# Two-layer transformer tower with token embedding, attention, gated experts and routing

A Trainium2 kernel in raw Bass, and a series of changes to it. Each change is traced through the code, then its result is given.

The sync queue loads `x` in chunks together with the packed weights, and the tensor engine sums 37 column-pair matmuls and a bias into `bank[0]` to embed 5 tokens for each of 128 samples. ScalarE applies the Gelu, evacuates transposes from `bank[1]` and `bank[2]` into `aT`, and computes inverse deviations through `Ln` and `Exp`. VectorE and GpSimd share the attention, gating and mixing products, and the tensor engine returns for each projection, including the `fc1` and `fc2` layers and the final expert routing. The eight PSUM banks are named by hand and reused from stage to stage, and `keep_warm` fills idle time with matmuls into `bank[7]`. Every order between engines comes from counted semaphores.

## The inputs

The reference program's inputs, by name, type and shape:

~~~text
x: float32 [128, 1, 84, 84]
L0_tok_weight: float32 [1600, 64]
L0_tok_bias: float32 [64]
L0_attn_Wq: float32 [64, 64]
L0_attn_Wk: float32 [64, 64]
L0_attn_Wv: float32 [64, 64]
L0_ffn_hl_w: float32 [4, 16, 64]
L0_ffn_hl_b: float32 [4, 16]
L0_ffn_wq: float32 [4, 4, 16, 16]
L0_ffn_wk: float32 [4, 16, 16]
L0_ffn_wv: float32 [4, 16, 16]
L0_ffn_gate_w: float32 [4, 4, 64]
L0_ffn_gate_b: float32 [4, 4]
L0_ffn_ln_g: float32 [16]
L0_ffn_ln_b: float32 [16]
L0_ffn_fc1_w: float32 [16, 16]
L0_ffn_fc1_b: float32 [16]
L0_ffn_fc2_w: float32 [16, 16]
L0_ffn_fc2_b: float32 [16]
L0_ffn_fnorm_g: float32 [16]
L0_ffn_fnorm_b: float32 [16]
L0_ffn_fgate_w: float32 [4, 64]
L1_attn_Wq: float32 [64, 64]
L1_attn_bq: float32 [64]
L1_attn_Wk: float32 [64, 64]
L1_attn_bk: float32 [64]
L1_attn_Wv: float32 [64, 64]
L1_attn_bv: float32 [64]
L1_attn_Wo: float32 [64, 64]
L1_attn_bo: float32 [64]
L1_ffn_W1: float32 [64, 256]
L1_ffn_b1: float32 [256]
L1_ffn_Wg: float32 [256, 8]
L1_ffn_bg: float32 [8]
L1_ffn_Wd: float32 [8, 256, 64]
L1_ffn_bd: float32 [8, 64]
~~~

## The kernel

This version passes the check below. Parts that the changes do not touch are left out, as marked.

~~~python
import concourse.bass as bass
from concourse import mybir
from contextlib import ExitStack
B, S, D = 128, 5, 64
PH, PW, SW = 64, 25, 12
PAIRS = (SW * (S - 1) + PW + 1) // 2
STEPS = SW // 2
NH, DH, NE = 4, 16, 4
NC = NE * NH
HID, E = 256, 8
KC = HID // 128
EPS, EPS_FFN = 1e-5, 1e-8
S0 = 3
S1 = S - S0
XCHUNKS = [(0, 2), (2, 6), (6, 12), (12, 18), (18, 24), (24, 30), (30, PAIRS)]
WSPLIT = D + 2 * 2 * D
def table(*entries):
    at, found = 0, {}
    for name, count in entries:
        found[name] = (at, count)
        at += count
    return found, at
TOKB, N_TOKB = table(("tok_b", S * D), ("ones", 128))
WA, N_WA = table(("q", D), ("k", D), ("v", D), ("centre", D))
WB, N_WB = table(("hl_t", D + 1), ("hl", D), ("bd_v", D), ("bd_vt", D), ("bd_g", NE * NC), ("bd_q", NE * D),
                 ("bd_k", D), ("fc1", D), ("fc2", D), ("ln_g", 1), ("ln_b", 1), ("fn_g", 1), ("fn_b", 1),
                 ("fg_block", NH * NH), ("fg_t", NH))
WC, N_WC = table(("q", D), ("k", D), ("bk", 1), ("bq", 1), ("v", D), ("bv", 1), ("o_t", D), ("bo", D),
                 ("ones", 128), ("w1", HID))
ROWS, N_ROWS = table(("wg", KC * E), ("gate_b", NC), ("bg", E), ("first", E), ("ln_g", D), ("ln_b", D),
                     ("fn_g", D), ("fn_b", D))
def vit_tower_kernel(nc: bass.Bass, x: bass.AP, w_tok: bass.AP, tokb: bass.AP, ident_in: bass.AP, wa: bass.AP,
# ... lines 33 to 35 left out
    ALU = mybir.AluOpType
    ACT = mybir.ActivationFunctionType
    X = mybir.AxisListType.X
    ctx = ExitStack()
    with ctx:
        def sb(name, shape, dt=fp32):
            return ctx.enter_context(nc.sbuf_tensor(name, shape, dt))
        def sem(name):
            return ctx.enter_context(nc.semaphore(name))
        x_sb = sb("x_sb", [128, PAIRS, B])
        wt_sb = sb("wt_sb", [128, D + STEPS * 2 * D])
        tokb_sb = sb("tokb_sb", [1, N_TOKB])
        ident = sb("ident", [128, 128])
        wa_sb = sb("wa_sb", [D, N_WA])
        wb_sb = sb("wb_sb", [D + 1, N_WB])
# ... lines 51 to 56 left out
        a0_t1 = sb("a0_t1", [D, D])
        a0_u = sb("a0_u", [D, D])
        a0_w = sb("a0_w", [D, 2 * D])
        f_r = sb("f_r", [D, D + NE * NC + NE * D])
        wf = sb("wf", [D + 1, 2 * D + NE * NC + NE * D])
        a1_t1 = sb("a1_t1", [D, D])
        a1_u = sb("a1_u", [D, D])
        a1_y = sb("a1_y", [D, D + 2])
        a1_w = sb("a1_w", [D, 2 * D + 2])
        a1_c = sb("a1_c", [B, 1 + D])
        fgw = sb("fgw", [D, NH * NH])
        fgc = sb("fgc", [B, NH])
        idle = sb("idle", [128, 512], bf16)
        h = sb("h", [B, S, D])
        hb = sb("hb", [B, S, D])
        st = sb("st", [B, S, 6])
        ag = sb("ag", [B, S, 2])
        lnv = sb("lnv", [B, S])
        rstd = sb("rstd", [B, S])
        rr = sb("rr", [B, S, S])
        ab = sb("ab", [B, S])
        ab2 = sb("ab2", [B, S])
        abst = sb("abst", [B, S, S])
        xc = sb("xc", [B, S, D])
        xa = sb("xa", [B, S, D])
        aT = sb("aT", [D + 1, S, B])
        q_hi = sb("q_hi", [B, S1, D])
        v_sb = sb("v_sb", [B, S, D])
# ... lines 85 to 92 left out
        FW = 2 * D + NE * NC
# ... lines 94 to 150 left out
        bank = [ctx.enter_context(nc.psum_tensor(f"bank{i}", [128, 512], fp32)) for i in range(8)]
        def part(tile, tab, name, n=None):
            a, c = tab[name]
            return tile[0:n, a:a + c] if n else tile[:, a:a + c]
# ... lines 155 to 226 left out
        def over(ap, n, at):
            shape = list(ap.shape)
            return ap.unsqueeze(at).broadcast_to(shape[:at] + [n] + shape[at:])
        LO, HI = slice(0, S0), slice(S0, S)
        def gate_products(engine, s):
            n = s + 1
            pe4 = fp[:, s, 0:n, :].rearrange("b t (e n) -> b (t e) n", n=NH)
            g4 = sxv[:, 0:n, 2 * D:FW].rearrange("b t (e f n) -> b t e f n", e=NE, n=NH)
            o = gprod[s][:, :, :, :].rearrange("b t e (f n) -> b (t e) f n", n=NH)
            last = None
            for t in range(n):
                last = engine.tensor_tensor(o[:, t * NE:(t + 1) * NE, :, :], g4[:, t, :, :, :],
                                            over(pe4[:, t * NE:(t + 1) * NE, :], NE, 2), ALU.mult)
            return last
        def mixed_products(engine, t):
            return engine.tensor_tensor(mixp[:, t:S, 1 + t, :].rearrange("b s (n d) -> b s n d", n=NH),
                                        over(sxv[:, t, D:2 * D].rearrange("b (n d) -> b n d", n=NH), S - t, 1),
                                        over(pc[:, t:S, t, :], DH, 3), ALU.mult)
        @block.sync
        def _(sp):
            def load_x(m):
                a, b = XCHUNKS[m]
                sp.dma_start(x_sb[:, a:b, :], x[:, a:b, :]).then_inc(x_in[m], 16)
            sp.dma_start(wt_sb[:, 0:WSPLIT], w_tok[:, 0:WSPLIT]).then_inc(wt_in[0], 16)
            load_x(0)
            sp.dma_start(wt_sb[:, WSPLIT:], w_tok[:, WSPLIT:]).then_inc(wt_in[1], 16)
            load_x(1)
            load_x(2)
            sp.dma_start(wa_sb[:, :], wa).then_inc(wa_in, 16)
            for m in range(3, len(XCHUNKS)):
                load_x(m)
            sp.dma_start(ident[:, :], ident_in).then_inc(ident_in_s, 16)
            sp.dma_start(tokb_sb[:, :], tokb).then_inc(tokb_in, 16)
            sp.dma_start(wb_sb[:, :], wb).then_inc(wb_in, 16)
            sp.dma_start(wc_sb[:, :], wc).then_inc(wc_in, 16)
            sp.dma_start(rows_sb[:, :], rows).then_inc(rows_in, 16)
            sp.dma_start(onehot_sb[:, :, :], onehot).then_inc(onehot_in, 16)
            sp.dma_start(gate_rows_sb[:, :, :], gate_rows).then_inc(gate_rows_in, 16)
            sp.dma_start(bd_sb[:, :], bd).then_inc(bd_in, 16)
            sp.dma_start(wd_sb[:, :, :], wd).then_inc(wd_in, 16)
            sp.wait_ge(fin_ready, 1)
            sp.dma_start(out, fin[:, :, :]).then_inc(out_done, 16)
            sp.wait_ge(out_done, 16)
        @block.gpsimd
        def _(pool):
            G = nc.gpsimd
            MUL = ALU.mult
            def attention(k, src):
                pool.wait_ge(h_ready, 2 * k - 1)
                pool.wait_ge(q_hi_ready, k)
                for s in range(S1):
                    last = G.tensor_tensor(prod[:, S0 + s, :, :], over(q_hi[:, s, :], S, 1), src[:, :, :], MUL)
                last.then_inc(sprod_hi, 1)
                if k == 2:
                    G.tensor_tensor(hb[:, :, :], h[:, :, :], over(a1_c[:, 1:1 + D], S, 1), ALU.add).then_inc(hb_ready, 1)
                pool.wait_ge(v_ready, k)
                pool.wait_ge(p_ready, k)
                for s in range(S0, S):
                    last = G.tensor_tensor(pvp[:, s, :, :], v_sb[:, :, :], over(p[:, s, :], D, 2), MUL)
                last.then_inc(pvp_hi, 1)
            attention(1, h)
            pool.wait_ge(sxv_act, 2)
            pool.wait_ge(sxv_dve, 1)
            for i, s in enumerate((4, 3)):
                n = s + 1
                pool.wait_ge(fq_ready, i + 1)
                G.tensor_tensor(fprod[s][:, :, :].rearrange("b t (e c) -> b t e c", e=NE),
                                over(fq_hi[:, s - S0, :].rearrange("b (e c) -> b e c", e=NE), n, 1),
                                over(sxv[:, 0:n, 0:D], NE, 2), MUL).then_inc(fprod_ready, 1)
            pool.wait_ge(fp_ready, 1)
            for s in (4, 3):
                gate_products(G, s).then_inc(gprod_ready, 1)
            pool.wait_ge(pc_ready, 1)
            for t in (2, 3, 4):
                last = mixed_products(G, t)
            last.then_inc(mixp_ready, 1)
            attention(2, h)
        @block.tensor
        def _(pe):
            def mm(o, lhsT, rhs, start=True, stop=True, **k):
                return nc.tensor.matmul(o, lhsT, rhs, start=start, stop=stop, **k)
            def keep_warm(n):
                for _ in range(n):
                    mm(bank[7][:, :], idle[:, 0:128], idle[:, :])
            def turn(k, src, wait_lo, n_lo, wait_hi, n_hi, hi_first=False):
                for lo in ((False, True) if hi_first else (True, False)):
                    pe.wait_ge(*((wait_lo, n_lo) if lo else (wait_hi, n_hi)))
                    for s in range(S)[LO if lo else HI]:
                        o = bank[1][0:D, s * B:(s + 1) * B] if lo else bank[2][0:D, (s - S0) * B:(s - S0 + 1) * B]
                        last = nc.tensor.transpose(o, src[:, s, :], ident[:, :])
                    last.then_inc(turned_lo if lo else turned_hi, 1)
            def attention(k, w, extra):
                pe.wait_ge(aT_hi, [0, 1, 5][k])
                for s in range(S0, S):
                    last = mm(bank[4][:, (s - S0) * D:(s - S0 + 1) * D], aT[0:D, s, :], w[:, 0:D])
                last.then_inc(q_hi_mm, 1)
                pe.wait_ge(aT_lo, [0, 1, 5][k])
                for s in range(S0):
                    last = mm(bank[3][:, s * D:(s + 1) * D], aT[0:D, s, :], w[:, 0:D])
                last.then_inc(q_lo_mm, 1)
                n = D + extra
                for s in range(S):
                    last = mm(bank[5][:, s * n:(s + 1) * n], aT[0:D, s, :], w[:, D:D + n])
                last.then_inc(v_mm, 1)
            pe.wait_ge(idle_ready, 1)
            keep_warm(7)
            h_ps = bank[0]
            centre = part(wa_sb, WA, "centre")
            pe.wait_ge(wt_in[0], 16)
            chunk = {a: m for m, (a, _) in enumerate(XCHUNKS)}
            for q in range(PAIRS):
                m, j = divmod(q, STEPS)
                if q in chunk:
                    pe.wait_ge(x_in[chunk[q]], 16)
                if q == 2:
                    pe.wait_ge(wt_in[1], 16)
                lo = m - 2 if j == 0 else m - 1
                w0 = 0 if j == 0 else D + 2 * D * j
                if lo < 0:
                    w0 -= lo * D
                    lo = 0
                hi = min(m, S - 1)
                mm(h_ps[:, lo * D:(hi + 1) * D], x_sb[:, q, :], wt_sb[:, w0:w0 + (hi + 1 - lo) * D],
                   start=(q == 0), stop=False, skip_group_check=True)
                if q == 18:
                    pe.wait_ge(wa_in, 16)
                    mm(bank[3][0:D, 0:D], part(wa_sb, WA, "q"), part(wa_sb, WA, "k")).then_inc(prep_mm, 1)
                if q == 24:
                    pe.wait_ge(prep_cp, 1)
                    mm(bank[3][0:D, 0:D], a0_t1[:, :], centre).then_inc(prep_mm, 1)
                if q == 30:
                    pe.wait_ge(prep_cp, 2)
                    mm(bank[3][0:D, 0:D], a0_u[:, :], centre)
                    mm(bank[3][0:D, D:2 * D], centre, part(wa_sb, WA, "v")).then_inc(prep_mm, 1)
            pe.wait_ge(tokb_in, 16)
            mm(h_ps[:, 0:S * D], part(tokb_sb, TOKB, "ones"), part(tokb_sb, TOKB, "tok_b"), start=False,
               skip_group_check=True).then_inc(tok_done, 1)
            keep_warm(3)
            pe.wait_ge(ident_in_s, 16)
            turn(1, h, h_ready, 1, h_ready, 1, hi_first=True)
            keep_warm(2)
            pe.wait_ge(prep_cp, 3)
            attention(1, a0_w, 0)
            pe.wait_ge(wb_in, 16)
            mm(bank[6][0:D, 0:NE * NC], part(wb_sb, WB, "bd_vt", D), part(wb_sb, WB, "bd_g", D))
            for e in range(NE):
                a = WB["bd_q"][0] + e * D
                last = mm(bank[6][0:D, NE * NC + e * D:NE * NC + (e + 1) * D], wb_sb[0:D, a:a + D],
                          part(wb_sb, WB, "bd_k", D))
            last.then_inc(prep_mm, 1)
            pe.wait_ge(wc_in, 16)
            c_q, c_k = part(wc_sb, WC, "q", D), part(wc_sb, WC, "k", D)
            c_bk, c_bq = part(wc_sb, WC, "bk", D), part(wc_sb, WC, "bq", D)
            mm(bank[0][0:D, 0:D], c_q, c_k)
            mm(bank[0][0:D, D:2 * D], part(wc_sb, WC, "v", D), part(wc_sb, WC, "o_t", D))
            mm(bank[0][0:D, 2 * D:2 * D + 1], c_q, c_bk)
            mm(bank[0][0:D, 2 * D + 1:2 * D + 2], c_k, c_bq)
            mm(bank[0][:, 192:193], c_bq.broadcast_to([D, B]), c_bk)
            mm(bank[0][:, 193:193 + D], part(wc_sb, WC, "bv", D).broadcast_to([D, B]), part(wc_sb, WC, "o_t", D),
               stop=False)
            mm(bank[0][:, 193:193 + D], part(wc_sb, WC, "ones", 1), part(wc_sb, WC, "bo", 1), start=False)
            mm(bank[0][:, 300:300 + NH], part(wb_sb, WB, "fn_b", D).broadcast_to([D, B]),
               part(wb_sb, WB, "fg_t", D)).then_inc(prep_mm, 1)
            keep_warm(8)
            pe.wait_ge(prep_cp, 4)
            mm(bank[6][0:D + 1, 0:D + NE * NC + NE * D], part(wb_sb, WB, "hl_t", D), f_r[:, :]).then_inc(prep_mm, 1)
            pe.wait_ge(prep_cp, 5)
            mm(bank[0][0:D, 0:D], a1_t1[:, :], centre)
            mm(bank[0][0:D, D:2 * D + 2], centre, a1_y[:, :]).then_inc(prep_mm, 1)
            keep_warm(8)
            pe.wait_ge(prep_cp, 7)
            mm(bank[0][0:D, 0:D], a1_u[:, :], centre).then_inc(prep_mm, 1)
            keep_warm(14)
            turn(2, xa, xa_lo, 1, xa_hi, 1)
            keep_warm(1)
            pe.wait_ge(prep_cp, 6)
            pe.wait_ge(aT_lo, 2)
            for s in range(S):
                if s == S0:
                    pe.wait_ge(aT_hi, 2)
                last = mm(bank[3 + s // 2][:, (s % 2) * FW:(s % 2 + 1) * FW], aT[:, s, :], wf[:, 0:FW])
                if s in (1, 3, 4):
                    last.then_inc(sxv_mm, 1)
            for s, o in ((4, bank[6][:, 0:NE * D]), (0, bank[0][:, 0:NE * D]), (1, bank[0][:, NE * D:2 * NE * D]),
                         (3, bank[1][:, 0:NE * D]), (2, bank[2][:, 0:NE * D])):
                if s == 0:
                    pe.wait_ge(prep_cp, 8)
                mm(o, aT[:, s, :], wf[:, FW:]).then_inc(fq_mm, 1)
            pe.wait_ge(sxv_act, 2)
            pe.wait_ge(sxv_dve, 1)
            pe.wait_ge(onehot_in, 16)
            for n in range(NH):
                last = mm(bank[5][:, n * S * DH:(n + 1) * S * DH], onehot_sb[:, n, :],
                          sxv[0:NH, :, n * DH:(n + 1) * DH])
            last.then_inc(resid_mm, 1)
            pe.wait_ge(pads_ready, 1)
            mm(bank[4][0:1, 0:1], pads[:, :], ones_col[:, :]).then_inc(pads_mm, 1)
            keep_warm(12)
            xh_s = xh[:, :, :].rearrange("b (s n) d -> b s (n d)", n=NH)
            turn(3, xh_s, xa_lo, 2, xa_lo, 2)
            keep_warm(1)
            fc1, fc2 = part(wb_sb, WB, "fc1"), part(wb_sb, WB, "fc2")
            pe.wait_ge(aT_lo, 3)
            mm(bank[3][0:D, 0:S0 * B], fc1, aT[:, LO, :]).then_inc(fc1_ready, 1)
            pe.wait_ge(aT_hi, 3)
            mm(bank[4][0:D, 0:S1 * B], fc1, aT[:, HI, :]).then_inc(fc1_ready, 1)
            for s in range(S):
                if s in (0, S0):
                    pe.wait_ge(hT_ready, 1 if s == 0 else 2)
                mm(bank[5][:, s * D:(s + 1) * D], aT[0:D, s, :], ident[0:D, 0:D], stop=False)
                last = mm(bank[5][:, s * D:(s + 1) * D], hT[:, s, :], fc2, start=False)
            last.then_inc(fc2_ready, 1)
            keep_warm(4)
            yc_s = yc[:, :, :].rearrange("b (s n) d -> b s (n d)", n=NH)
            turn(4, yc_s, yc_ready, 1, yc_ready, 1)
            keep_warm(1)
            pe.wait_ge(aT_lo, 4)
            for s in range(S):
                if s == S0:
                    pe.wait_ge(aT_hi, 4)
                last = mm(bank[0][:, s * NC:(s + 1) * NC], aT[0:D, s, :], fgw[:, :])
            last.then_inc(fgl_mm, 1)
            keep_warm(16)
            turn(5, h, h_ready, 3, h_ready, 3, hi_first=True)
            keep_warm(2)
            attention(2, a1_w, 2)
            keep_warm(40)
            turn(6, xa, xa_lo, 3, xa_hi, 2)
            keep_warm(1)
            w1 = WC["w1"][0]
            pe.wait_ge(aT_lo, 6)
            for c in range(KC):
                mm(bank[3 + c][:, 0:S0 * B], wc_sb[:, w1 + c * 128:w1 + (c + 1) * 128], aT[:, LO, :]).then_inc(w1_ready, 1)
            pe.wait_ge(aT_hi, 6)
            for c in range(KC):
                mm(bank[5 + c][:, 0:S1 * B], wc_sb[:, w1 + c * 128:w1 + (c + 1) * 128], aT[:, HI, :]).then_inc(w1_ready, 1)
            pe.wait_ge(rows_in, 16)
            wg = ROWS["wg"][0]
            for s in range(S):
                if s in (0, S0):
                    pe.wait_ge(gT_ready, 2 if s == 0 else 4)
                for c in range(KC):
                    last = mm(bank[0][:, s * E:(s + 1) * E], gT[:, c, s, :], rows_sb[:, wg + c * E:wg + (c + 1) * E],
# ... lines 470 to 472 left out
            for s in range(S):
# ... lines 474 to 476 left out
                if s == 2:
                    pe.wait_ge(wsel_ready, 1)
                    nc.tensor.transpose(bank[6][0:S * E, 320:320 + B], wsel[:, :, :].rearrange("b s e -> b (s e)"),
                                        ident[:, :]).then_inc(wsel_turned, 1)
                if s == 3:
                    pe.wait_ge(wselT_ready, 1)
                    pe.wait_ge(bd_in, 16)
                    mm(bank[7][:, 0:S * D], ident[:, :], h[:, :, :], stop=False)
                    mm(bank[7][:, 0:S * D], wselT[:, :], bd_sb[:, :], start=False).then_inc(base_ready, 1)
        @block.scalar
        def _(act):
            A = nc.scalar
            steps = [0]
            def inverse_std(k, out_, tmp, var, scale, eps):
                act.wait_ge(var_ready, k)
                A.activation(tmp, var, ACT.Ln, bias=eps[:, :], scale=scale).then_inc(act_step, 1)
                steps[0] += 1
                act.wait_ge(act_step, steps[0])
                A.activation(out_, tmp, ACT.Exp, scale=-0.5).then_inc(rstd_ready, 1)
            def evacuate(lo, k, g=None, b=None):
                act.wait_ge(turned_lo if lo else turned_hi, k)
                n = S0 if lo else S1
                src = bank[1 if lo else 2][0:D, 0:n * B].rearrange("d (s b) -> d s b", b=B)
                dst = aT[0:D, LO if lo else HI, :]
                if g is None:
                    A.copy(dst, src).then_inc(aT_lo if lo else aT_hi, 1)
                else:
                    A.activation(dst, src, ACT.Identity, scale=g, bias=b).then_inc(aT_lo if lo else aT_hi, 1)
            def exponent(k, out_, in_, scale=1.0):
                act.wait_ge(sc_ready, k)
                A.activation(out_, in_, ACT.Exp, scale=scale).then_inc(exp_ready, 1)
            def attention(k, k_var, extra):
                evacuate(False, [0, 1, 5][k])
                evacuate(True, [0, 1, 5][k])
                act.wait_ge(q_hi_mm, k)
                A.copy(q_hi[:, :, :], bank[4][:, 0:S1 * D].rearrange("b (s d) -> b s d", d=D)).then_inc(q_hi_ready, 1)
                inverse_std(k_var, rstd[:, :], lnv[:, :], ag[:, :, 1], 1.0, c_eps)
                act.wait_ge(rstd_ready, k_var)
                act.wait_ge(v_mm, k)
                n = D + extra
                if extra:
                    A.copy(ab_sb[:, :, :], bank[5][:, 0:S * n].rearrange("b (s c) -> b s c", c=n)[:, :, D:n]
                           ).then_inc(v_ab, 1)
                for s in range(S):
                    last = A.activation(v_sb[:, s, :], bank[5][:, s * n:s * n + D], ACT.Copy, scale=rstd[:, s:s + 1])
                last.then_inc(v_ready, 1)
            A.preload_act_table_set("gelu_and_others")
            act.wait_ge(prep_mm, 1)
            A.copy(a0_t1[:, :], bank[3][0:D, 0:D]).then_inc(prep_cp, 1)
            act.wait_ge(prep_mm, 2)
            A.copy(a0_u[:, :], bank[3][0:D, 0:D]).then_inc(prep_cp, 1)
            act.wait_ge(prep_mm, 3)
            A.copy(a0_w[:, :], bank[3][0:D, 0:2 * D]).then_inc(prep_cp, 1)
            act.wait_ge(tok_done, 1)
            A.activation(h[:, :, :], bank[0][:, 0:S * D].rearrange("b (s d) -> b s d", d=D), ACT.Gelu).then_inc(h_ready, 1)
            act.wait_ge(turned_hi, 1)
            A.preload_act_table_set("natural_log_exp_and_others")
            attention(1, 1, 0)
            act.wait_ge(prep_mm, 4)
            A.copy(f_r[:, D:], bank[6][0:D, 0:NE * NC + NE * D])
            A.copy(f_r[:, 0:D], part(wb_sb, WB, "bd_v", D)).then_inc(prep_cp, 1)
            exponent(1, p[:, :, :], sc[:, :, :])
            act.wait_ge(prep_mm, 5)
            A.copy(a1_t1[:, :], bank[0][0:D, 0:D])
            A.copy(a1_y[:, :], bank[0][0:D, D:2 * D + 2])
            A.copy(a1_c[:, :], bank[0][:, 192:193 + D])
            A.copy(fgc[:, :], bank[0][:, 300:300 + NH]).then_inc(prep_cp, 1)
            act.wait_ge(prep_mm, 6)
            A.copy(wf[:, D:], bank[6][0:D + 1, 0:D + NE * NC + NE * D])
            A.copy(wf[:, 0:D], part(wb_sb, WB, "hl")).then_inc(prep_cp, 1)
            act.wait_ge(prep_mm, 7)
            A.copy(a1_w[:, D:], bank[0][0:D, D:2 * D + 2])
            A.copy(a1_u[:, :], bank[0][0:D, 0:D]).then_inc(prep_cp, 1)
            act.wait_ge(prep_mm, 8)
            A.copy(a1_w[:, 0:D], bank[0][0:D, 0:D])
            A.activation(fgw[:, :], part(wb_sb, WB, "fg_block", D), ACT.Copy,
                         scale=part(wb_sb, WB, "fn_g", D)).then_inc(prep_cp, 1)
            inverse_std(2, rstd[:, :], lnv[:, :], ag[:, :, 1], 1.0, c_eps)
            evacuate(True, 2)
            act.wait_ge(sxv_mm, 2)
            A.copy(sxv[:, 2:4, :], bank[4][:, 0:2 * FW].rearrange("b (s c) -> b s c", c=FW)).then_inc(sxv_act, 1)
            act.wait_ge(sxv_mm, 3)
            A.copy(sxv[:, 4, :], bank[5][:, 0:FW]).then_inc(sxv_act, 1)
            act.wait_ge(fq_mm, 1)
            A.copy(fq_hi[:, 1, :], bank[6][:, 0:NE * D]).then_inc(fq_ready, 1)
            act.wait_ge(fq_mm, 4)
            A.copy(fq_hi[:, 0, :], bank[1][:, 0:NE * D]).then_inc(fq_ready, 1)
            act.wait_ge(resid_mm, 1)
            for n in range(NH):
                last = A.copy(mixp[:, :, 0, n * DH:(n + 1) * DH],
# ... lines 567 to 570 left out
            inverse_std(3, rs[:, :], ls[:, :], s2[:, :], 1.0 / DH, c_epsf)
            evacuate(True, 3, part(wb_sb, WB, "ln_g", D), part(wb_sb, WB, "ln_b", D))
            evacuate(False, 3, part(wb_sb, WB, "ln_g", D), part(wb_sb, WB, "ln_b", D))
            evacuate(True, 4)
            evacuate(False, 4)
            inverse_std(4, rs[:, :], ls[:, :], s2[:, :], 1.0 / DH, c_epsf)
# ... lines 577 to 579 left out
            inverse_std(6, rstd[:, :], lnv[:, :], ag[:, :, 1], 1.0, c_eps)
            act.wait_ge(rstd_ready, 6)
            A.preload_act_table_set("gelu_and_others")
            evacuate(True, 6)
            for c in range(KC):
                act.wait_ge(w1_ready, 1 + c)
                A.activation(gT[:, c, LO, :], bank[3 + c][:, 0:S0 * B].rearrange("p (s b) -> p s b", b=B),
                             ACT.Gelu).then_inc(gT_ready, 1)
            for c in range(KC):
                act.wait_ge(w1_ready, 3 + c)
                A.activation(gT[:, c, HI, :], bank[5 + c][:, 0:S1 * B].rearrange("p (s b) -> p s b", b=B),
                             ACT.Gelu).then_inc(gT_ready, 1)
            act.wait_ge(gT_ready, 4)
            A.preload_act_table_set("natural_log_exp_and_others")
            exponent(6, me[:, :, :], mt[:, :, :])
            act.wait_ge(wsel_turned, 1)
            A.copy(wselT[:, :], bank[6][0:S * E, 320:320 + B]).then_inc(wselT_ready, 1)
        @block.vector
        def _(dve):
            V = nc.vector
            MUL, ADD, SUB = ALU.mult, ALU.add, ALU.subtract
            steps = [0]
            def step(ins):
                steps[0] += 1
                ins.then_inc(dve_step, 1)
                return steps[0]
            def done(n):
                dve.wait_ge(dve_step, n)
            def link(ins):
                done(step(ins))
            V.memset(idle[:, :], 0.0).then_inc(idle_ready, 1)
            V.memset(aT[D:D + 1, :, :], 1.0)
            V.memset(hT[D:D + 1, :, :], 1.0)
# ... lines 613 to 616 left out
            def statistics(k_var, halves=((0, S),)):
                for s in range(S):
                    last = V.bn_stats(st[:, s, :], h[:, s, :])
                link(last)
                for s in range(S):
                    last = V.bn_aggr(ag[:, s, :], st[:, s, :])
                last.then_inc(var_ready, 1)
                dve.wait_ge(var_ready, k_var)
            def normalise(k_var):
                statistics(k_var)
                link(V.tensor_tensor(xc[:, :, :], h[:, :, :], over(ag[:, :, 0], D, 2), SUB))
                dve.wait_ge(rstd_ready, k_var)
                V.tensor_tensor(xa[:, LO, :], xc[:, LO, :], over(rstd[:, LO], D, 2), MUL).then_inc(xa_lo, 1)
                V.tensor_tensor(xa[:, HI, :], xc[:, HI, :], over(rstd[:, HI], D, 2), MUL).then_inc(xa_hi, 1)
            def evacuate_hi(k):
                dve.wait_ge(turned_hi, k)
                V.tensor_copy(aT[0:D, HI, :], bank[2][0:D, 0:S1 * B].rearrange("d (s b) -> d s b", b=B)
                              ).then_inc(aT_hi, 1)
            def attention(k, k_var, k_exp, residual):
                statistics(k_var)
                dve.wait_ge(q_lo_mm, k)
                link(V.tensor_tensor(prod[:, LO, :, :],
                                     over(bank[3][:, 0:S0 * D].rearrange("b (s d) -> b s d", d=D), S, 2),
                                     over(h[:, :, :], S0, 1), MUL))
                n_lo = step(V.tensor_reduce(sc[:, LO, :], prod[:, LO, :, :], X, ADD))
                dve.wait_ge(rstd_ready, k_var)
                n_rr = step(V.tensor_tensor(rr[:, :, :], over(rstd[:, :], S, 2), over(rstd[:, :], S, 1), MUL))
                if k == 2:
                    dve.wait_ge(v_ab, 1)
                    n = step(V.tensor_tensor(ab[:, :], ab_sb[:, :, 0], rstd[:, :], MUL))
                    n2 = step(V.tensor_tensor(ab2[:, :], ab_sb[:, :, 1], rstd[:, :], MUL))
                    done(n)
                    link(V.tensor_scalar(ab[:, :], ab[:, :], a1_c[:, 0:1], None, ADD))
                    n_rr = step(V.tensor_tensor(abst[:, :, :], over(ab[:, :], S, 2), over(ab2[:, :], S, 1), ADD))
                dve.wait_ge(sprod_hi, k)
                link(V.tensor_reduce(sc[:, HI, :], prod[:, HI, :, :], X, ADD))
                link(V.tensor_tensor(sc[:, :, :], sc[:, :, :], rr[:, :, :], MUL))
                if k == 2:
                    link(V.tensor_tensor(sc[:, :, :], sc[:, :, :], abst[:, :, :], ADD))
                link(V.tensor_reduce(mx[:, :], sc[:, :, :], X, ALU.max))
                V.tensor_tensor(sc[:, :, :], sc[:, :, :], over(mx[:, :], S, 2), SUB).then_inc(sc_ready, 1)
                dve.wait_ge(exp_ready, k_exp)
                link(V.tensor_reduce(sm[:, :], p[:, :, :], X, ADD))
                link(V.reciprocal(sm[:, :], sm[:, :]))
                scale = float(D) ** -0.5 if k == 1 else 1.0
                V.scalar_tensor_tensor(p[:, :, :], p[:, :, :], scale, over(sm[:, :], S, 2), MUL, MUL).then_inc(p_ready, 1)
                dve.wait_ge(p_ready, k)
                dve.wait_ge(v_ready, k)
                link(V.tensor_tensor(pvp[:, LO, :, :], over(v_sb[:, :, :], S0, 1), over(p[:, LO, :], D, 3), MUL))
                link(V.tensor_reduce(att[:, LO, :], pvp[:, LO, :, :].rearrange("b s t d -> b s d t"), X, ADD))
                dve.wait_ge(pvp_hi, k)
                link(V.tensor_reduce(att[:, HI, :], pvp[:, HI, :, :].rearrange("b s t d -> b s d t"), X, ADD))
                return V.tensor_tensor(h[:, :, :], residual[:, :, :], att[:, :, :], ADD)
            def inner_statistics(yc_sem=None):
                link(V.tensor_reduce(s1[:, :], y[:, :, :], X, ADD))
                c = V.scalar_tensor_tensor(yc[:, :, :], over(s1[:, :], DH, 2), -1.0 / DH, y[:, :, :], MUL, ADD)
                if yc_sem is not None:
                    c.then_inc(yc_sem, 1)
                    dve.wait_ge(yc_sem, 1)
                else:
                    link(c)
                link(V.tensor_tensor(sq[:, :, :], yc[:, :, :], yc[:, :, :], MUL))
                V.tensor_reduce(s2[:, :], sq[:, :, :], X, ADD).then_inc(var_ready, 1)
# ... lines 680 to 690 left out
            for s in range(S0):
                dve.wait_ge(fq_mm, order[s])
                if s == 2:
                    dve.wait_ge(sxv_act, 1)
# ... lines 695 to 702 left out
            def score_sums(s):
                return V.tensor_reduce(fs[:, s, 0:s + 1, :].rearrange("b t c -> b (t c)"),
                                       fprod[s][:, :, :].rearrange("b t (c d) -> b (t c) d", d=DH), X, ADD)
# ... lines 706 to 726 left out
            def gate_sums(s):
                return V.tensor_reduce(lg[:, s, :], gprod[s][:, :, :, :].rearrange("b t e c -> b c (t e)"), X, ADD)
# ... lines 729 to 736 left out
                def fix(ins):
                    fixes[0] += 1
                    ins.then_inc(fix_step, 1)
                    dve.wait_ge(fix_step, fixes[0])
# ... lines 741 to 760 left out
            def by_gate(t):
                return t[:, :, :].rearrange("b s (e h) -> b s e h", h=NH)
# ... lines 763 to 769 left out
            V.tensor_reduce(pc[:, :, :, :].rearrange("b s t h -> b (s t) h"),
                            pcp[:, :, :, :].rearrange("b s t (e h) -> b (s t) h e", h=NH), X, ADD).then_inc(pc_ready, 1)
            dve.wait_ge(pc_ready, 1)
            mixed_products(V, 0)
            link(mixed_products(V, 1))
            dve.wait_ge(resid_ready, 1)
            def mixed_sums(s):
                return V.tensor_reduce(y[:, s * NH:(s + 1) * NH, :].rearrange("b n d -> b (n d)"),
                                       mixp[:, s, 0:s + 2, :].rearrange("b t c -> b c t"), X, ADD)
# ... lines 779 to 836 left out
            link(V.tensor_tensor(ml[:, :, :], bank[0][:, 0:S * E].rearrange("b (s e) -> b s e", s=S),
                                 over(part(rows_sb, ROWS, "bg"), S, 1), ADD))
            link(V.tensor_reduce(mlm[:, :], ml[:, :, :], X, ALU.max))
            V.tensor_tensor(mt[:, :, :], ml[:, :, :], over(mlm[:, :], E, 2), SUB).then_inc(sc_ready, 1)
# ... lines 841 to 845 left out
            link(V.tensor_tensor(mt[:, :, :], mp[:, :, :], over(mlm[:, :], E, 2), ALU.is_equal))
            link(V.tensor_tensor(mt[:, :, :], mt[:, :, :], over(part(rows_sb, ROWS, "first"), S, 1), MUL))
            link(V.tensor_reduce(mlm[:, :], mt[:, :, :], X, ALU.max))
            link(V.tensor_tensor(mt[:, :, :], mt[:, :, :], over(mlm[:, :], E, 2), ALU.is_equal))
# ... lines 850 to 858 left out
            V.tensor_tensor(fin[:, :, :], bank[7][:, 0:S * D].rearrange("b (s d) -> b s d", s=S), ysum[:, :, :],
                            ADD).then_inc(fin_ready, 1)
def kernel(**inputs):
    import numpy as np
    import concourse.bacc as _bacc
    from concourse import mybir as _mybir
    from concourse.bass_utils import run_bass_kernel_spmd as _run
    i = {k: np.asarray(v) for k, v in inputs.items()}
    f = np.float32
    x = i["x"][:, 0, :PH, :2 * PAIRS].reshape(B, PH, PAIRS, 2).transpose(3, 1, 2, 0).reshape(128, PAIRS, B)
    wt = i["L0_tok_weight"].reshape(PH, PW, D)
    tok = np.zeros((2, PH, D + STEPS * 2 * D), f)
    tok[0, :, 0:D] = wt[:, PW - 1]
    for j in range(STEPS):
        for c in range(2):
            a = D + 2 * D * j
            tok[c, :, a:a + D] = wt[:, SW + 2 * j + c]
            tok[c, :, a + D:a + 2 * D] = wt[:, 2 * j + c]
    tok = tok.reshape(128, -1)
    def heads(w):
        m = np.zeros((NH, w.shape[1], NH, w.shape[2]), f)
        for n in range(NH):
            m[n, :, n, :] = w[n]
        return m.reshape(NH * w.shape[1], NH * w.shape[2])
    def same(w):
        return heads(np.broadcast_to(w, (NH, DH, DH)))
    def row(a, b):
        return np.concatenate([a, b.reshape(1, -1)], axis=0)
    def pack(tab, n, rows, **blocks):
        a = np.zeros((rows, n), f)
        for name, block in blocks.items():
            block = block if block.ndim == 2 else block.reshape(-1, 1)
            a[:block.shape[0], tab[name][0]:tab[name][0] + block.shape[1]] = block
        return a
    def all_rows(v):
        return np.broadcast_to(v.reshape(1, -1), (128, v.size))
    tokb = pack(TOKB, N_TOKB, 1, tok_b=np.tile(i["L0_tok_bias"], S)[None], ones=np.ones((1, 128), f))
    wa = pack(WA, N_WA, D, q=i["L0_attn_Wq"], k=i["L0_attn_Wk"], v=i["L0_attn_Wv"].T,
# ... lines 897 to 908 left out
    wb = pack(WB, N_WB, D + 1, hl_t=np.concatenate([hl, hb[:, None]], axis=1), hl=row(hl.T, hb), bd_v=wv.T, bd_vt=wv,
# ... lines 910 to 912 left out
              fc1=row(same(i["L0_ffn_fc1_w"].T), np.tile(i["L0_ffn_fc1_b"], NH)),
              fc2=row(same(i["L0_ffn_fc2_w"].T), np.tile(i["L0_ffn_fc2_b"], NH)),
              ln_g=np.tile(i["L0_ffn_ln_g"], NH), ln_b=np.tile(i["L0_ffn_ln_b"], NH),
              fn_g=np.tile(i["L0_ffn_fnorm_g"], NH), fn_b=np.tile(i["L0_ffn_fnorm_b"], NH),
# ... lines 917 to 920 left out
    rows = pack(ROWS, N_ROWS, 128, wg=i["L1_ffn_Wg"].reshape(KC, 128, E).transpose(1, 0, 2).reshape(128, -1),
                gate_b=all_rows(i["L0_ffn_gate_b"].T), bg=all_rows(i["L1_ffn_bg"]),
                first=all_rows(np.arange(E, 0, -1, dtype=f)),
                ln_g=all_rows(np.tile(i["L0_ffn_ln_g"], NH)), ln_b=all_rows(np.tile(i["L0_ffn_ln_b"], NH)),
                fn_g=all_rows(np.tile(i["L0_ffn_fnorm_g"], NH)), fn_b=all_rows(np.tile(i["L0_ffn_fnorm_b"], NH)))
# ... lines 926 to 932 left out
    for name, a in (("x", x), ("w_tok", tok), ("tokb", tokb), ("ident", np.eye(128, dtype=f)), ("wa", wa), ("wb", wb),
# ... lines 934 to 936 left out
        args.append(nc.dram_tensor(f"in_{name}", a.shape, _mybir.dt.from_np(a.dtype), kind="ExternalInput").ap())
    args.append(nc.dram_tensor("out_0", (B, S, D), _mybir.dt.from_np(np.dtype(f)), kind="ExternalOutput").ap())
# ... lines 939 to 942 left out
~~~

## The check

Each version is built for the chip and then run in the instruction-level simulator with its race detector on. The run must end, and the outputs must be finite and agree with the reference within bounds. A version can fail by a data race (a PSUM bank conflict among them), a semaphore race, a deadlock, NaN or inf, wrong values, a read of memory that it has not written, or a refusal by the build. The simulator fills memory that was never written with NaN and refuses most reads of bytes that still belong to an earlier tile.

## Change 1, to the kernel above

~~~diff
--- before.py
+++ after.py
@@ -12,8 +12,10 @@
 EPS, EPS_FFN = 1e-5, 1e-8
 S0 = 3
 S1 = S - S0
-XCHUNKS = [(0, 2), (2, 6), (6, 12), (12, 18), (18, 24), (24, 30), (30, PAIRS)]
-WSPLIT = D + 2 * 2 * D
+XCHUNKS = [(7, 9), (9, 12), (12, 18), (18, 24), (24, 30), (30, PAIRS), (0, 4), (4, 7)]
+W_LAST = 2 * 2 * D
+W_AT = [W_LAST + D, 0, 2 * D] + [W_LAST + D + 2 * D * (j - 2) for j in range(3, STEPS)]
+WSPLIT = W_LAST
 def table(*entries):
     at, found = 0, {}
     for name, count in entries:
@@ -66,7 +68,7 @@
         a1_c = sb("a1_c", [B, 1 + D])
         fgw = sb("fgw", [D, NH * NH])
         fgc = sb("fgc", [B, NH])
-        idle = sb("idle", [128, 512], bf16)
+        idle = sb("idle", [128, 128], bf16)
         h = sb("h", [B, S, D])
         hb = sb("hb", [B, S, D])
         st = sb("st", [B, S, 6])
@@ -256,7 +258,6 @@
             for m in range(3, len(XCHUNKS)):
                 load_x(m)
             sp.dma_start(ident[:, :], ident_in).then_inc(ident_in_s, 16)
-            sp.dma_start(tokb_sb[:, :], tokb).then_inc(tokb_in, 16)
             sp.dma_start(wb_sb[:, :], wb).then_inc(wb_in, 16)
             sp.dma_start(wc_sb[:, :], wc).then_inc(wc_in, 16)
             sp.dma_start(rows_sb[:, :], rows).then_inc(rows_in, 16)
@@ -271,6 +272,7 @@
         def _(pool):
             G = nc.gpsimd
             MUL = ALU.mult
+            pool.dma_start(tokb_sb[:, :], tokb).then_inc(tokb_in, 16)
             def attention(k, src):
                 pool.wait_ge(h_ready, 2 * k - 1)
                 pool.wait_ge(q_hi_ready, k)
@@ -307,7 +309,7 @@
                 return nc.tensor.matmul(o, lhsT, rhs, start=start, stop=stop, **k)
             def keep_warm(n):
                 for _ in range(n):
-                    mm(bank[7][:, :], idle[:, 0:128], idle[:, :])
+                    mm(bank[7][:, :], idle[:, :], idle[:, 0:1].broadcast_to([128, 512]))
             def turn(k, src, wait_lo, n_lo, wait_hi, n_hi, hi_first=False):
                 for lo in ((False, True) if hi_first else (True, False)):
                     pe.wait_ge(*((wait_lo, n_lo) if lo else (wait_hi, n_hi)))
@@ -329,39 +331,41 @@
                     last = mm(bank[5][:, s * n:(s + 1) * n], aT[0:D, s, :], w[:, D:D + n])
                 last.then_inc(v_mm, 1)
             pe.wait_ge(idle_ready, 1)
-            keep_warm(7)
+            keep_warm(9)
             h_ps = bank[0]
+            pe.wait_ge(tokb_in, 16)
+            mm(h_ps[:, 0:S * D], part(tokb_sb, TOKB, "ones"), part(tokb_sb, TOKB, "tok_b"), stop=False,
+               skip_group_check=True)
             centre = part(wa_sb, WA, "centre")
             pe.wait_ge(wt_in[0], 16)
+            order = [q for a, b in XCHUNKS for q in range(a, b)]
             chunk = {a: m for m, (a, _) in enumerate(XCHUNKS)}
-            for q in range(PAIRS):
+            for i, q in enumerate(order):
                 m, j = divmod(q, STEPS)
                 if q in chunk:
                     pe.wait_ge(x_in[chunk[q]], 16)
-                if q == 2:
+                if i == 2:
                     pe.wait_ge(wt_in[1], 16)
                 lo = m - 2 if j == 0 else m - 1
-                w0 = 0 if j == 0 else D + 2 * D * j
+                w0 = W_LAST if j == 0 else W_AT[j]
                 if lo < 0:
                     w0 -= lo * D
                     lo = 0
                 hi = min(m, S - 1)
-                mm(h_ps[:, lo * D:(hi + 1) * D], x_sb[:, q, :], wt_sb[:, w0:w0 + (hi + 1 - lo) * D],
-                   start=(q == 0), stop=False, skip_group_check=True)
-                if q == 18:
+                last = mm(h_ps[:, lo * D:(hi + 1) * D], x_sb[:, q, :], wt_sb[:, w0:w0 + (hi + 1 - lo) * D],
+                          start=False, stop=(i == PAIRS - 1), skip_group_check=True)
+                if i == 18:
                     pe.wait_ge(wa_in, 16)
                     mm(bank[3][0:D, 0:D], part(wa_sb, WA, "q"), part(wa_sb, WA, "k")).then_inc(prep_mm, 1)
-                if q == 24:
+                if i == 24:
                     pe.wait_ge(prep_cp, 1)
                     mm(bank[3][0:D, 0:D], a0_t1[:, :], centre).then_inc(prep_mm, 1)
-                if q == 30:
+                if i == 30:
                     pe.wait_ge(prep_cp, 2)
                     mm(bank[3][0:D, 0:D], a0_u[:, :], centre)
                     mm(bank[3][0:D, D:2 * D], centre, part(wa_sb, WA, "v")).then_inc(prep_mm, 1)
-            pe.wait_ge(tokb_in, 16)
-            mm(h_ps[:, 0:S * D], part(tokb_sb, TOKB, "ones"), part(tokb_sb, TOKB, "tok_b"), start=False,
-               skip_group_check=True).then_inc(tok_done, 1)
-            keep_warm(3)
+            last.then_inc(tok_done, 1)
+            keep_warm(2)
             pe.wait_ge(ident_in_s, 16)
             turn(1, h, h_ready, 1, h_ready, 1, hi_first=True)
             keep_warm(2)
@@ -510,6 +514,8 @@
                 evacuate(True, [0, 1, 5][k])
                 act.wait_ge(q_hi_mm, k)
                 A.copy(q_hi[:, :, :], bank[4][:, 0:S1 * D].rearrange("b (s d) -> b s d", d=D)).then_inc(q_hi_ready, 1)
+                if k == 1:
+                    A.preload_act_table_set("natural_log_exp_and_others")
                 inverse_std(k_var, rstd[:, :], lnv[:, :], ag[:, :, 1], 1.0, c_eps)
                 act.wait_ge(rstd_ready, k_var)
                 act.wait_ge(v_mm, k)
@@ -529,8 +535,6 @@
             A.copy(a0_w[:, :], bank[3][0:D, 0:2 * D]).then_inc(prep_cp, 1)
             act.wait_ge(tok_done, 1)
             A.activation(h[:, :, :], bank[0][:, 0:S * D].rearrange("b (s d) -> b s d", d=D), ACT.Gelu).then_inc(h_ready, 1)
-            act.wait_ge(turned_hi, 1)
-            A.preload_act_table_set("natural_log_exp_and_others")
             attention(1, 1, 0)
             act.wait_ge(prep_mm, 4)
             A.copy(f_r[:, D:], bank[6][0:D, 0:NE * NC + NE * D])
@@ -868,10 +872,10 @@
     x = i["x"][:, 0, :PH, :2 * PAIRS].reshape(B, PH, PAIRS, 2).transpose(3, 1, 2, 0).reshape(128, PAIRS, B)
     wt = i["L0_tok_weight"].reshape(PH, PW, D)
     tok = np.zeros((2, PH, D + STEPS * 2 * D), f)
-    tok[0, :, 0:D] = wt[:, PW - 1]
+    tok[0, :, W_LAST:W_LAST + D] = wt[:, PW - 1]
     for j in range(STEPS):
         for c in range(2):
-            a = D + 2 * D * j
+            a = W_AT[j]
             tok[c, :, a:a + D] = wt[:, SW + 2 * j + c]
             tok[c, :, a + D:a + 2 * D] = wt[:, 2 * j + c]
     tok = tok.reshape(128, -1)
~~~

The change reorders the `x` chunks and weight columns, moves the `tokb` load to the GpSimd queue and its bias matmul first, reads `idle` by broadcast, and moves a table preload. Two things are to be checked: whether `W_AT` and `WSPLIT` give each matmul its packed, already loaded columns of `wt_sb`, and whether the bias matmul opens every column of `bank[0]` that later matmuls accumulate into.

`D` is 64, so `W_LAST` is 256 and `W_AT` is [320, 0, 128, 448, 576, 704]. The 128-column blocks at those starts and the 64 columns at 256 tile 0 to 832 without overlap, and the host packs with the same names. A step with `j == 0` reads from 256, so the last tap and block 320 stay adjacent. `w0 -= lo * D` moves q = 0 to 384:448 and q = 6 to 320:448, the blocks of existing windows. `order` begins 7, 8, whose j are 1 and 2, reading 0:128 and 128:256. `WSPLIT` is 256, so `wt_in[0]` covers both, and `if i == 2:` waits for the rest.

The bias matmul writes 128 partitions by 320 columns with the default `start=True`, behind `tokb_in`, which one GpSimd transfer with no wait before it supplies. All 320 columns become written. The 37 later matmuls use `start=False`, and `hi` is at most 4, so none passes column 320 and each adds. Matmuls complete in order, so `last.then_inc(tok_done, 1)` covers the sum.

Verdict: it passes the check.

Result: the version passed the check.

## Change 2, on top of change 1

~~~diff
--- before.py
+++ after.py
@@ -258,6 +258,7 @@
             for m in range(3, len(XCHUNKS)):
                 load_x(m)
             sp.dma_start(ident[:, :], ident_in).then_inc(ident_in_s, 16)
+            sp.dma_start(tokb_sb[:, :], tokb).then_inc(tokb_in, 16)
             sp.dma_start(wb_sb[:, :], wb).then_inc(wb_in, 16)
             sp.dma_start(wc_sb[:, :], wc).then_inc(wc_in, 16)
             sp.dma_start(rows_sb[:, :], rows).then_inc(rows_in, 16)
@@ -272,7 +273,6 @@
         def _(pool):
             G = nc.gpsimd
             MUL = ALU.mult
-            pool.dma_start(tokb_sb[:, :], tokb).then_inc(tokb_in, 16)
             def attention(k, src):
                 pool.wait_ge(h_ready, 2 * k - 1)
                 pool.wait_ge(q_hi_ready, k)
@@ -425,7 +425,8 @@
             last.then_inc(resid_mm, 1)
             pe.wait_ge(pads_ready, 1)
             mm(bank[4][0:1, 0:1], pads[:, :], ones_col[:, :]).then_inc(pads_mm, 1)
-            keep_warm(12)
+            pe.wait_ge(pc_ready, 1)
+            keep_warm(19)
             xh_s = xh[:, :, :].rearrange("b (s n) d -> b s (n d)", n=NH)
             turn(3, xh_s, xa_lo, 2, xa_lo, 2)
             keep_warm(1)
@@ -435,12 +436,14 @@
             pe.wait_ge(aT_hi, 3)
             mm(bank[4][0:D, 0:S1 * B], fc1, aT[:, HI, :]).then_inc(fc1_ready, 1)
             for s in range(S):
+                mm(bank[5][:, s * D:(s + 1) * D], aT[0:D, s, :], ident[0:D, 0:D], start=(s == 0), stop=False,
+                   skip_group_check=True)
+            for s in range(S):
                 if s in (0, S0):
                     pe.wait_ge(hT_ready, 1 if s == 0 else 2)
-                mm(bank[5][:, s * D:(s + 1) * D], aT[0:D, s, :], ident[0:D, 0:D], stop=False)
-                last = mm(bank[5][:, s * D:(s + 1) * D], hT[:, s, :], fc2, start=False)
+                last = mm(bank[5][:, s * D:(s + 1) * D], hT[:, s, :], fc2, start=False, skip_group_check=True)
             last.then_inc(fc2_ready, 1)
-            keep_warm(4)
+            keep_warm(8)
             yc_s = yc[:, :, :].rearrange("b (s n) d -> b s (n d)", n=NH)
             turn(4, yc_s, yc_ready, 1, yc_ready, 1)
             keep_warm(1)
~~~

The change returns the `tokb` load to the sync queue, adds a `pc_ready` wait, alters `keep_warm` counts, and issues all identity matmuls into `bank[5]` before the `fc2` ones. Two things are to be checked: whether each `fc2` matmul adds to its identity product under the `start` flags given, and whether the `resid_mm` results in `bank[5]` are read before the identity matmuls write there.

The identity matmuls write `bank[5]` columns `s * D` to `(s + 1) * D` on 128 partitions, and only s = 0 has `start=True`. The Trainium skill, "PSUM — Partial Sum Buffer", says that such a matmul clears the written bits of the whole bank on the quadrants it writes, and that a matmul without it overwrites where the bit is clear and adds where it is set. So s = 0 clears the bank, s = 1 to 4 overwrite their own columns and set their bits, and all five `fc2` matmuls with `start=False` add.

The `resid_mm` results fill `bank[5]` columns 0 to 320. Their readers are the ScalarE copies into `mixp[:, :, 0, ...]`. On that strict FIFO queue the copies stand ahead of `inverse_std(3, ...)` and of both evacuations numbered 3. The identity matmuls stand behind `pe.wait_ge(aT_lo, 3)` and `pe.wait_ge(aT_hi, 3)`, so the copies come first. The sync queue issues the `tokb` load before its only waits, `fin_ready` and `out_done`, so `tokb_in` fills without the tensor engine.

Verdict: it passes the check.

Result: the version passed the check.

## Change 3, to the kernel above

~~~diff
--- before.py
+++ after.py
@@ -12,7 +12,7 @@
 EPS, EPS_FFN = 1e-5, 1e-8
 S0 = 3
 S1 = S - S0
-XCHUNKS = [(0, 2), (2, 6), (6, 12), (12, 18), (18, 24), (24, 30), (30, PAIRS)]
+XCHUNKS = [(0, 2), (2, 6), (6, 12), (12, 18), (18, 24), (24, 30), (30, 34), (34, PAIRS)]
 WSPLIT = D + 2 * 2 * D
 def table(*entries):
     at, found = 0, {}
@@ -247,6 +247,7 @@
             def load_x(m):
                 a, b = XCHUNKS[m]
                 sp.dma_start(x_sb[:, a:b, :], x[:, a:b, :]).then_inc(x_in[m], 16)
+            sp.dma_start(tokb_sb[:, :], tokb).then_inc(tokb_in, 16)
             sp.dma_start(wt_sb[:, 0:WSPLIT], w_tok[:, 0:WSPLIT]).then_inc(wt_in[0], 16)
             load_x(0)
             sp.dma_start(wt_sb[:, WSPLIT:], w_tok[:, WSPLIT:]).then_inc(wt_in[1], 16)
@@ -256,7 +257,6 @@
             for m in range(3, len(XCHUNKS)):
                 load_x(m)
             sp.dma_start(ident[:, :], ident_in).then_inc(ident_in_s, 16)
-            sp.dma_start(tokb_sb[:, :], tokb).then_inc(tokb_in, 16)
             sp.dma_start(wb_sb[:, :], wb).then_inc(wb_in, 16)
             sp.dma_start(wc_sb[:, :], wc).then_inc(wc_in, 16)
             sp.dma_start(rows_sb[:, :], rows).then_inc(rows_in, 16)
@@ -329,8 +329,11 @@
                     last = mm(bank[5][:, s * n:(s + 1) * n], aT[0:D, s, :], w[:, D:D + n])
                 last.then_inc(v_mm, 1)
             pe.wait_ge(idle_ready, 1)
-            keep_warm(7)
+            keep_warm(9)
             h_ps = bank[0]
+            pe.wait_ge(tokb_in, 16)
+            mm(h_ps[:, 0:S * D], part(tokb_sb, TOKB, "ones"), part(tokb_sb, TOKB, "tok_b"), stop=False,
+               skip_group_check=True)
             centre = part(wa_sb, WA, "centre")
             pe.wait_ge(wt_in[0], 16)
             chunk = {a: m for m, (a, _) in enumerate(XCHUNKS)}
@@ -346,8 +349,8 @@
                     w0 -= lo * D
                     lo = 0
                 hi = min(m, S - 1)
-                mm(h_ps[:, lo * D:(hi + 1) * D], x_sb[:, q, :], wt_sb[:, w0:w0 + (hi + 1 - lo) * D],
-                   start=(q == 0), stop=False, skip_group_check=True)
+                last = mm(h_ps[:, lo * D:(hi + 1) * D], x_sb[:, q, :], wt_sb[:, w0:w0 + (hi + 1 - lo) * D],
+                          start=False, stop=(q == PAIRS - 1), skip_group_check=True)
                 if q == 18:
                     pe.wait_ge(wa_in, 16)
                     mm(bank[3][0:D, 0:D], part(wa_sb, WA, "q"), part(wa_sb, WA, "k")).then_inc(prep_mm, 1)
@@ -358,10 +361,8 @@
                     pe.wait_ge(prep_cp, 2)
                     mm(bank[3][0:D, 0:D], a0_u[:, :], centre)
                     mm(bank[3][0:D, D:2 * D], centre, part(wa_sb, WA, "v")).then_inc(prep_mm, 1)
-            pe.wait_ge(tokb_in, 16)
-            mm(h_ps[:, 0:S * D], part(tokb_sb, TOKB, "ones"), part(tokb_sb, TOKB, "tok_b"), start=False,
-               skip_group_check=True).then_inc(tok_done, 1)
-            keep_warm(3)
+            last.then_inc(tok_done, 1)
+            keep_warm(2)
             pe.wait_ge(ident_in_s, 16)
             turn(1, h, h_ready, 1, h_ready, 1, hi_first=True)
             keep_warm(2)
@@ -421,7 +422,8 @@
             last.then_inc(resid_mm, 1)
             pe.wait_ge(pads_ready, 1)
             mm(bank[4][0:1, 0:1], pads[:, :], ones_col[:, :]).then_inc(pads_mm, 1)
-            keep_warm(12)
+            pe.wait_ge(pc_ready, 1)
+            keep_warm(19)
             xh_s = xh[:, :, :].rearrange("b (s n) d -> b s (n d)", n=NH)
             turn(3, xh_s, xa_lo, 2, xa_lo, 2)
             keep_warm(1)
@@ -431,12 +433,13 @@
             pe.wait_ge(aT_hi, 3)
             mm(bank[4][0:D, 0:S1 * B], fc1, aT[:, HI, :]).then_inc(fc1_ready, 1)
             for s in range(S):
+                mm(bank[5][:, s * D:(s + 1) * D], aT[0:D, s, :], ident[0:D, 0:D], stop=False, skip_group_check=True)
+            for s in range(S):
                 if s in (0, S0):
                     pe.wait_ge(hT_ready, 1 if s == 0 else 2)
-                mm(bank[5][:, s * D:(s + 1) * D], aT[0:D, s, :], ident[0:D, 0:D], stop=False)
-                last = mm(bank[5][:, s * D:(s + 1) * D], hT[:, s, :], fc2, start=False)
+                last = mm(bank[5][:, s * D:(s + 1) * D], hT[:, s, :], fc2, start=False, skip_group_check=True)
             last.then_inc(fc2_ready, 1)
-            keep_warm(4)
+            keep_warm(8)
             yc_s = yc[:, :, :].rearrange("b (s n) d -> b s (n d)", n=NH)
             turn(4, yc_s, yc_ready, 1, yc_ready, 1)
             keep_warm(1)
@@ -510,6 +513,8 @@
                 evacuate(True, [0, 1, 5][k])
                 act.wait_ge(q_hi_mm, k)
                 A.copy(q_hi[:, :, :], bank[4][:, 0:S1 * D].rearrange("b (s d) -> b s d", d=D)).then_inc(q_hi_ready, 1)
+                if k == 1:
+                    A.preload_act_table_set("natural_log_exp_and_others")
                 inverse_std(k_var, rstd[:, :], lnv[:, :], ag[:, :, 1], 1.0, c_eps)
                 act.wait_ge(rstd_ready, k_var)
                 act.wait_ge(v_mm, k)
@@ -529,8 +534,6 @@
             A.copy(a0_w[:, :], bank[3][0:D, 0:2 * D]).then_inc(prep_cp, 1)
             act.wait_ge(tok_done, 1)
             A.activation(h[:, :, :], bank[0][:, 0:S * D].rearrange("b (s d) -> b s d", d=D), ACT.Gelu).then_inc(h_ready, 1)
-            act.wait_ge(turned_hi, 1)
-            A.preload_act_table_set("natural_log_exp_and_others")
             attention(1, 1, 0)
             act.wait_ge(prep_mm, 4)
             A.copy(f_r[:, D:], bank[6][0:D, 0:NE * NC + NE * D])
~~~

The change splits the last `x` chunk, moves the `tokb` load and bias matmul first, moves a table preload, adds a `pc_ready` wait, and issues the identity matmuls ahead of the `fc2` ones. Two things are to be checked: whether the bias matmul opens all of `bank[0]` that later matmuls accumulate into, and whether each `fc2` matmul adds to its identity product in `bank[5]`.

The bias matmul writes `h_ps[:, 0:S * D]`, 128 partitions by 320 columns, with `start` left at the default `True` in `def mm(o, lhsT, rhs, start=True, stop=True, **k)`. The 37 matmuls that follow use `start=False` and stay at or below column 320, because `hi` is at most 4. All of them add to the bias, so `bank[0]` is right.

In `bank[5]` the five identity matmuls now come first, and each one also takes the default `start=True`. The Trainium skill, "PSUM — Partial Sum Buffer", says that a starting matmul clears the written bits of the whole bank on the quadrants it writes, and leaves the data. The outputs cover all 128 partitions, so s = 1 clears the bits of columns 0:64, and so on. After s = 4 only columns 256:320 are marked written.

The `fc2` matmuls use `start=False`. For s = 0 to 3 they meet clear bits and overwrite the identity product, so four of the five tokens lose their residual term. Only s = 4 adds. Nothing stops, and the lost term reaches the output.

Verdict: it gives wrong values.

Result: the version gave wrong values.

~~~text
output 0 (128, 5, 64): relative error 4.246e-01 (under 2e-2 is asked for); farthest at (44, 0, 2): -1.4851763248443604 for 0.8799570798873901
~~~
